# A change to a kernel

A Trainium2 kernel in raw Bass. Each change is traced through the code before it is run; then its result is given, and at the end why.

## The inputs

From the reference program:

~~~python
kernel_name = 'mk_xattn_ffn_d1_seqx_r4_d366f7'
~~~

The reference program's inputs, by name, type and shape:

~~~text
x: float32 [2, 1024, 256]
ctx_1024: float32 [2, 77, 256]
L0_xattn_ln_m_g: float32 [256]
L0_xattn_ln_m_b: float32 [256]
L0_xattn_ln_l_g: float32 [256]
L0_xattn_ln_l_b: float32 [256]
L0_xattn_Wq: float32 [256, 1024]
L0_xattn_Wkv: float32 [256, 2048]
L0_xattn_Wout: float32 [1024, 256]
L0_ffn_group_centroids: float32 [8, 256]
L0_ffn_expert_centroids: float32 [32, 256]
L0_ffn_bias: float32 [32]
L0_ffn_wg: float32 [32, 256, 512]
L0_ffn_wu: float32 [32, 256, 512]
L0_ffn_wd: float32 [32, 512, 256]
L0_ffn_sg: float32 [256, 512]
L0_ffn_su: float32 [256, 512]
L0_ffn_sd: float32 [512, 256]
~~~

## The kernel

This version passes the check below. Parts that the changes do not touch are left out, as marked.

~~~python
from contextlib import ExitStack
import concourse.bass as bass
from concourse import mybir
F32 = mybir.dt.float32
F32R = mybir.dt.float32r
I32 = mybir.dt.int32
U32 = mybir.dt.uint32
ALU = mybir.AluOpType
ACT = mybir.ActivationFunctionType
AX = mybir.AxisListType
P = 128
class Chain:
    def __init__(self, eng, sem):
        self.eng, self.sem, self.n = eng, sem, 0
# ... lines 15 to 19 left out
QUADS = 4
KEY_TILES = 9
TURNS = 8
TURNS_B = TURNS // 2
GROUPS = 4
GT = 4
LAST_D = QUADS - 1
LAST_T = TURNS - 1
FILLS = 5
SCATTERS = GT * 4
WPIECES = 3
HIDS = 4
MAX_STEPS = 6
KEY_PIECES = 3
# ... lines 34 to 38 left out
        pp = n // 2
# ... lines 40 to 60 left out
        after = {(0, 1): own_max[1:2],
                 (0, 4): own_max[4:5],
                 (0, 6): own_max[5:],
                 (0, 8): [own("row", d, 1), next_max[0], old("sum", prev)],
                 (1, 1): [],
                 (1, 2): [old("norm", prev), next_max[1]],
# ... lines 67 to 93 left out
def extra_events():
    extra = {}
    def put(block, h, kt, place, *events):
        extra.setdefault((block // QUADS, block % QUADS, h, kt), []).extend((place, ev) for ev in events)
# ... lines 98 to 101 left out
    def c(block, *events):
        put(block, 0, 5, "end", *events)
    def d(block, *events):
        put(block, 1, 8, "end", *events)
# ... lines 106 to 164 left out
    for i in range(SCATTERS):
# ... lines 166 to 177 stand in the diff
    before = [("w", 0), ("kv", 0), ("zn",), ("k", 0, 0), ("hi", "k", 0, 0, (0, 1)), ("q", 0, 0), ("kv", 1),
              ("lo", "k", 0, 0), ("hi", "q", 0, 0, (0, 1)), ("hi", "q", 0, 0, (2, 3)), ("zc",), ("k", 0, 2),
# ... lines 180 to 183 left out
    plan = [(ev, 0) for ev in before]
# ... lines 185 to 187 left out
    for T in range(TURNS):
        for slot in slots:
            more = extra.get((T,) + slot[0][0][1:], [])
# ... lines 191 to 198 stand in the diff
    end = [ev for slot in slots for ev, back in slot if back == 1]
    assert [ev[0] for ev in end] == ["av"] * 3 + ["sum", "norm", "out", "out"]
    scats = [[("scat", g, i) for i in range(SCATTERS)] for g in range(GROUPS)]
    av, total, norm, outs = end[:3], end[3], end[4], end[5:]
    def hidden(c, ht):
        return [("up", c, ht), ("silu", c, ht)] + ([("high", c, ht - 1)] if ht else []) + \
# ... lines 205 to 228 stand in the diff
    CT = ctx_in.shape[1]
    INNER = Wq.shape[1]
    DH = 64
    H = INNER // DH
    HP = H // 2
    DT = D // P
    QT_N = S // P
    NT = B * QT_N
    NTOK = B * S
    KEYS = S + CT
    KT_N = QT_N + 1
    G, E = group_c.shape[0], expert_c.shape[0]
    TOPG, TOPK = G // 2, 4
    PER_G = E // G
    HID = wg.shape[2]
    HT = HID // P
    CAP = max(1, int(NTOK / E * TOPK * 1.25))
    CAP_TILES = [(c, min(P, CAP - c)) for c in range(0, CAP, P)]
    CTL = len(CAP_TILES)
    SLOTS = E * CAP
    RW = D + 16
    TOK, GATES, IDS = D, D + 1, D + 1 + TOPK
    EPS = 1e-5
    GE = G + E
    FP = 64
    FJ = CAP // FP
    GTOK = GT * P
# ... lines 256 to 264 stand in the diff
            for i in range(4):
                JOB["y", ev[1], i] = jobs
                jobs += 1
        if ev[0] == "hi" and ev[4][-1] == (1 if ev[1] == "k" else 3):
            HI_N[ev[1:4], T] = len(HI_N) + 1
    PADS = jobs % 2
    TURNED_IN = [T for ev, T in PLAN if ev[0] == "turned" and ev[2] == DT - 1]
    J_EXPERT = jobs + PADS
    assert DT == 2 and KT_N == KEY_TILES and TOPG == TOPK and B == 2 and TURNS == HP and HT == HIDS
# ... lines 274 to 280 stand in the diff
    assert PIECE_W >= PIECE and PIECE_W % 2 == 1 and 2 * MAX_STEPS == 4 * KEY_PIECES and PIECE_W < 512
    ST_T = O_T * 2 * KT_N
    ADD_T = O_T * 2 * (KT_N - 1)
    xslots = nc.dram_tensor("x_slots", [SLOTS + NTOK * TOPK, RW], F32, kind="Internal").ap()
# ... lines 285 to 287 left out
    with ExitStack() as stack:
        def sb(name, shape, dt=F32):
            return stack.enter_context(nc.sbuf_tensor(name, shape, dt))
        def sem(name):
            return stack.enter_context(nc.semaphore(name))
        x_sb = sb("x_sb", [P, NT, D])
# ... lines 294 to 305 left out
        arena = sb("arena", [P, R_VALS + 2 * KT_N * P + DT * 3 * P + 6 * 512])
# ... lines 307 to 315 left out
        k1, k2 = [], []
# ... lines 317 to 319 left out
        q1, q2 = ([carve(S) for _ in range(2)] for _ in range(2))
# ... lines 321 to 338 left out
        hid_hi, hid_lo = (carve(HT * 512, "p (k n) -> p k n", k=HT) for _ in range(2))
        xe_hi, xe_lo = (carve(DT * CAP, "p (k n) -> p k n", k=DT) for _ in range(2))
# ... lines 341 to 343 left out
        xg, y_sb = ([carve(CTL * n, "p (c n) -> p c n", c=CTL) for _ in range(2)] for n in (RW, D))
        silu = [carve(512) for _ in range(2)]
# ... lines 346 to 348 left out
        hid32 = [arena[:, lo:lo + 512] for lo in at_hid]
        hT_hi, hT_lo = kvT_hi[:, :, 0:NTOK], kvT_lo[:, :, 0:NTOK]
# ... lines 351 to 365 left out
        sc = carve(GT * GE, "p (t g) -> p t g", t=GT)
        masked, chosen, before = (carve(GT * E, "p (t e) -> p t e", t=GT) for _ in range(3))
# ... lines 368 to 370 left out
        ident = sb("ident", [P, P])
# ... lines 372 to 376 left out
        cen = spare[0:GE, B * D:B * D + D]
# ... lines 378 to 388 left out
        piece_max = sb("piece_max", [P, 4, KEY_PIECES])
# ... lines 390 to 404 left out
        ROWK = [slice(0, DH), slice(DH, P)]
        OTHER = [slice(DH, P), slice(0, DH)]
        MROW = [slice(DH, DH + 4), slice(0, 4)]
        K2ROWS = [DH + 4, P]
        ps_m = stack.enter_context(nc.psum_tensor("ps_m", [P, 2, 512], F32))
        ps_st = stack.enter_context(nc.psum_tensor("ps_st", [P, 3, 512], F32))
# ... lines 411 to 416 stand in the diff
        small_in, wout_in, w_in = (sem(n) for n in ("small_in", "wout_in", "w_in"))
        init_out, xslots_out, final_out = (sem(n) for n in ("init_out", "xslots_out", "final_out"))
        fill_ready = sem("fill_ready")
        ew_in, down_in = ([sem(f"{name}{i}") for i in range(2)] for name in ("ew_in", "down_in"))
        rows_in = [sem(f"rows_in{i}") for i in range(2)]
# ... lines 422 to 425 left out
        dve_seq, act_seq, pool_seq = (sem(n) for n in ("dve_seq", "act_seq", "pool_seq"))
        pool_step = sem("pool_step")
        added = sem("added")
# ... lines 429 to 434 stand in the diff
        kv_split = [sem(f"kv_split{i}") for i in range(B)]
        w_hi_ready, w_split, pair_hi = (sem(n) for n in ("w_hi_ready", "w_split", "pair_hi"))
        max_ready, max_done, neg_done = sem("max_ready"), sem("max_done"), sem("neg_done")
        st_ready, exp_done = sem("st_ready"), sem("exp_done")
        o_ready, o_free, o_normed = (sem(n) for n in ("o_ready", "o_free", "o_normed"))
        h_ready, h_hi, chosen_ready, gate_in, gate_exp, slots_ready = (
            sem(n) for n in ("h_ready", "h_hi", "chosen_ready", "gate_in", "gate_exp", "slots_ready"))
        w_hi_done, w_lo_done, xe_hi_done = (sem(n) for n in ("w_hi_done", "w_lo_done", "xe_hi_done"))
        gu_ready, silu_done, gu_free = (sem(n) for n in ("gu_ready", "silu_done", "gu_free"))
        hid_hi_done, hid_done = sem("hid_hi_done"), sem("hid_done")
# ... lines 445 to 447 left out
        def exp_of(T, d, h, kt):
# ... lines 449 to 460 stand in the diff
        @block.sync
        def _(sp):
# ... lines 463 to 485 left out
            def load_down(slot, w):
# ... lines 487 to 492 stand in the diff
                    sp.wait_ge(pair_hi, max(HI_N[("k", pp, i), T] for i in range(3)))
# ... lines 494 to 506 left out
                if ev == ("wload", 0):
                    sp.wait_ge(o_ready, LAST_T * O_T + 2)
                    sp.dma_start(gate_up(shared_raw, 0), sg.rearrange("(k p) n -> p k n", p=P)).then_inc(ew_in[0], 16)
                if ev == ("wload", 1):
                    sp.wait_ge(w_lo_done, 1)
                    sp.dma_start(gate_up(shared_raw, 0), su.rearrange("(k p) n -> p k n", p=P)).then_inc(ew_in[0], 16)
                if ev == ("wload", 2):
                    job_filled(sp, JOB[("out", LAST_D - 1, 1), LAST_T])
                    sp.wait_ge(added, add_of(LAST_T, LAST_D, 0, 5))
                    load_down(0, sd.rearrange("(k p) n -> p k n", p=P))
                if ev[0] == "sum" and n > PLAN.index((("wload", 2), LAST_T)):
                    job_filled(sp, JOB[ev, T])
# ... lines 519 to 531 stand in the diff
                    sp.wait_ge(w_lo_done, turn * (2 * WPIECES) + par * WPIECES)
# ... lines 533 to 551 stand in the diff
                feed(1, i, True)
            sp.wait_ge(add_out, 16 * CTL * E)
# ... lines 554 to 557 left out
        def _(pool):
# ... lines 559 to 596 left out
            for ev, T in PLAN:
# ... lines 598 to 622 left out
                if kind == "wl" and ev[1] == 2:
# ... lines 624 to 629 stand in the diff
                        pool.wait_ge(slots_ready, g + 1)
# ... lines 631 to 654 left out
        def _(pe):
# ... lines 656 to 663 left out
            def product(ps, pairs):
                for n, (a, m) in enumerate(pairs):
                    mm = pe.matmul(ps, a, m, start=(n == 0), stop=(n == len(pairs) - 1))
                return mm
# ... lines 668 to 679 left out
            def down(slot, tiles, banks, g0, claim, done):
                d_h, d_l, d_raw = down_of(ws_hi[slot][2]), down_of(ws_lo[slot][2]), down_of(w_raw[slot][:, 2 * W:3 * W])
                order = [(k, c) for k in range(HT) for c in range(2)]
                order += [(k, c) for c in range(2, len(tiles)) for k in range(HT)]
                for k, c in order:
                    lo, rows = tiles[c]
                    if k == 0:
                        claim(c)
                    if c == 0:
                        pe.wait_ge(hid_done, g0 + k + 1 + 2)
                    if rows < P:
                        for h in range(2):
                            mm = pe.matmul(banks[c][ROWK[h], :], hid32[k][:, lo:lo + rows],
                                           d_raw[:, k, h * P:(h + 1) * P], start=(k == 0), stop=(k == HT - 1),
                                           skip_group_check=True)
                    else:
                        for n, (a, m) in enumerate(split_pairs(hid_hi[:, k, lo:lo + rows], hid_lo[:, k, lo:lo + rows],
                                                               d_h[:, k, :], d_l[:, k, :])):
                            mm = pe.matmul(banks[c], a, m, start=(k == 0 and n == 0), stop=(k == HT - 1 and n == 2))
                    if k == HT - 1:
                        mm.then_inc(done[c], 1)
            for ev, T in PLAN:
                kind, a = ev[0], ev[1] if len(ev) > 1 else None
# ... lines 703 to 710 stand in the diff
                        for b in range(B):
                            mm = pe.transpose(zc_bank[:, k, b * P:b * P + CT], zc_sb[:, b, k * P:(k + 1) * P],
                                              ident[0:CT, 0:CT])
                        mm.then_inc(zt_ready, 1)
                if kind == "zt":
                    pe.wait_ge(zs_ready, a + 1)
                    for k in range(DT):
# ... lines 718 to 724 stand in the diff
                    if kind == "k" and i == 0:
                        pe.wait_ge(w_split, 2 * T + pp + 1)
# ... lines 727 to 735 left out
                    if w == CT:
                        pairs = [(w_hp[:, k, c, :], kvT[:, k, lo:lo + w]) for k in range(DT)]
                    else:
# ... lines 739 to 745 stand in the diff
                        rows = P if t < QT_N else CT
# ... lines 747 to 753 stand in the diff
                    if h == 0 and i == 0:
                        pe.wait_ge(pair_hi, max([HI_N[("q", pp, d % 2), T]] + [HI_N[("k", pp, i_), T] for i_ in range(3)]))
# ... lines 756 to 773 stand in the diff
                    n = SCORES.index(ev)
                    rows = P if kt < QT_N else CT
# ... lines 776 to 804 left out
                if kind == "sum":
                    pe.wait_ge(added, add_of(T, a, 1, KT_N - 1))
# ... lines 807 to 817 stand in the diff
                        pe.wait_ge(wout_in, 16)
                    for i in range(2):
# ... lines 820 to 845 stand in the diff
                    if ev[2] == 0:
# ... lines 847 to 860 stand in the diff
                    jj = J_EXPERT + par * DT + k
                    bank_free(pe, jj, turn * DT)
                    for c, (lo, rows) in enumerate(CAP_TILES):
                        mm = pe.transpose(ps_t[jj % 2][:, lo:lo + rows], xg[par][0:rows, c, k * P:(k + 1) * P],
                                          ident[0:rows, 0:rows])
                    mm.then_inc(job_ready[jj % 2], 1)
# ... lines 867 to 874 left out
            def expert_down(par, turn):
                pe.wait_ge(w_lo_done, turn * (2 * WPIECES) + (par + 2) * WPIECES)
                y0 = turn * (2 * CTL) + par * CTL
                down((par + 1) % 2, CAP_TILES,
# ... lines 879 to 885 stand in the diff
                expert_down(0, i)
# ... lines 887 to 894 left out
            expert_down(1, last)
# ... lines 896 to 905 stand in the diff
            def spread(src, sts, lo, n, rows=P):
# ... lines 907 to 1013 left out
                seq.wait()
# ... lines 1015 to 1023 stand in the diff
            def places_b(g):
# ... lines 1025 to 1051 left out
            roots_in = 6
            for ev, T in PLAN:
# ... lines 1054 to 1060 stand in the diff
                    dve.wait_ge(std_ready, 3)
# ... lines 1062 to 1088 left out
                if kind == "zs":
# ... lines 1090 to 1093 left out
                    dve.sem_inc(zs_ready, 1)
# ... lines 1095 to 1101 stand in the diff
                                                gb[:, 1, k:k + 1], ALU.mult, ALU.add)
# ... lines 1103 to 1109 left out
                if kind == "w":
                    dve.wait_ge(w_hi_ready, 2 * T + a + 1)
                    dve.tensor_tensor(w_lo[:, :, :, :], w_hp[:, :, 0:2, :], w_hi[:, :, :, :].bitcast(F32),
                                      ALU.subtract).then_inc(w_split, 1)
# ... lines 1114 to 1120 stand in the diff
                        if which == "k":
                            ins = dve.tensor_tensor(k1[pp][h][OTHER[h], lo:lo + w], bank[ROWK[h], 0:w],
                                                    k1[pp][h][ROWK[h], lo:lo + w].bitcast(F32), ALU.subtract)
                        else:
                            ins = dve.scalar_tensor_tensor(q2[h][ROWK[h], lo:lo + w], bank[ROWK[h], 0:w],
                                                           DH ** -0.5, q1[h][ROWK[h], lo:lo + w].bitcast(F32),
                                                           ALU.mult, ALU.subtract)
# ... lines 1128 to 1139 stand in the diff
                if kind == "row":
# ... lines 1141 to 1188 left out
                if kind == "low":
                    _, g, k = ev
# ... lines 1191 to 1204 stand in the diff
                if kind == "mask_a":
# ... lines 1206 to 1221 left out
                if kind == "places_a":
# ... lines 1223 to 1228 stand in the diff
                    dve.wait_ge(hid_done, n + 1)
# ... lines 1230 to 1236 stand in the diff
                    dve.tensor_tensor(ws_lo[0][a], shared_raw[0], ws_hi[0][a].bitcast(F32), ALU.subtract)\
                       .then_inc(w_lo_done, 1)
                if kind == "down":
                    for i in range(4):
# ... lines 1241 to 1248 stand in the diff
                    dve.tensor_tensor(ws_lo[1][a], w_raw[1][:, weights_lo_1], ws_hi[1][a].bitcast(F32),
# ... lines 1250 to 1256 stand in the diff
                                  ws_hi[slot][piece].bitcast(F32), ALU.subtract).then_inc(w_lo_done, 1)
            def hidden(g0, width, between=None):
                split = width // P * P
                def low(ht):
                    dve.wait_ge(hid_hi_done, g0 + ht + 1)
                    dve.tensor_tensor(hid_lo[:, ht, 0:split], hid32[ht][:, 0:split],
                                      hid_hi[:, ht, 0:split].bitcast(F32), ALU.subtract).then_inc(hid_done, 1)
                for ht in range(HT):
                    dve.wait_ge(hid_done, g0 + ht + 1)
                    dve.wait_ge(silu_done, g0 + ht + 1)
                    dve.tensor_tensor(hid32[ht][:, 0:width], silu[ht % 2][:, 0:width],
                                      ps_st[:, ht % 2, 0:width], ALU.mult).then_inc(gu_free, 1)
                    if ht:
                        low(ht - 1)
                    if between:
                        between(ht)
                low(HT - 1)
            def rows_lo(par, turn):
# ... lines 1275 to 1282 stand in the diff
                dve.wait_ge(ysb_free, e + 1)
                dve.tensor_copy(ids[:, par, 0:CTL - 1], xg[par][:, 0:CTL - 1, TOK]).then_inc(ids_done, 1)
# ... lines 1285 to 1291 left out
            def expert(par, turn, more=True):
# ... lines 1293 to 1296 left out
                if more:
# ... lines 1298 to 1304 stand in the diff
            expert(0, E // 2 - 1)
            expert(1, E // 2 - 1, False)
        @block.scalar
        def _(act):
# ... lines 1309 to 1330 left out
            for ev, T in PLAN:
# ... lines 1332 to 1338 stand in the diff
                        if k == 0:
# ... lines 1340 to 1372 left out
                if kind == "hi":
                    _, which, pp, i, parts = ev
                    jn = JOB[(which, pp, i), T]
                    lo, w = ((0, 512), (512, 512), (S, CT))[i]
                    job_filled(act, jn)
# ... lines 1378 to 1387 stand in the diff
                    t, n = ((0, 4), (4, 4), (8, 1))[ev[2]]
# ... lines 1389 to 1406 left out
                if kind == "ws":
# ... lines 1408 to 1412 left out
                    act.activation(ws_hi[0][a], raw, ACT.Copy).then_inc(w_hi_done, 1)
                if kind == "silu":
# ... lines 1415 to 1420 stand in the diff
                    if a == 0:
# ... lines 1422 to 1443 left out
            def rows_hi(par, turn):
# ... lines 1445 to 1451 stand in the diff
                        act.wait_ge(ew_in[par], turn * 32 + 64)
# ... lines 1453 to 1465 left out
                act.wait_ge(ysb_free, turn * 2 + par + 1)
# ... lines 1467 to 1473 stand in the diff
            expert(0, E // 2 - 1)
# ... lines 1475 to 1478 left out
def kernel(**inputs):
# ... lines 1480 to 1485 left out
    for name in _INS:
        a = _np.ascontiguousarray(inputs[name])
        arrays[f"in_{name}_dram"] = a
        args.append(nc.dram_tensor(f"in_{name}_dram", a.shape, _mybir.dt.from_np(a.dtype), kind="ExternalInput").ap())
# ... lines 1490 to 1493 left out
~~~

## The check

Each version is built for the chip and then run in the instruction-level simulator with its race detector on. The run must end, and the outputs must be finite and agree with the reference within bounds. A version can fail by a data race, a semaphore race, a deadlock, NaN or inf, wrong values, a read of memory that it has not written, or a refusal by the build. The simulator fills memory that was never written with NaN and refuses most reads of bytes that still belong to an earlier tile. The race detector takes semaphore waits and drains, with what follows from them, as order. Queue order serves between TensorE's matmuls and transposes, except in the row-tile case below; on another engine it does not order a compute instruction's write after an earlier compute instruction's read, whatever the distance. It also counts as data races, when nothing orders them, two engines on one PSUM bank and 32-partition quadrant, reads included; two matmuls from different row tiles of one tiling mode into one bank and quadrant; and two Pool instructions in which different Q7 cores both read or both write the same 16 partitions, the cores being counted from each operand's start partition. A wait on an engine's compute instruction covers its earlier compute instructions. Most reads of SBUF or PSUM bytes last written under another tensor's name are refused, padding included.

## Change 1, to the kernel above

~~~diff
--- before.py
+++ after.py
@@ -166,12 +166,13 @@
         put(24 + i // 4, *spots[i % 4], "end", ("scat", 0, i))
         put(28 + i // 4, *spots[i % 4], "end", ("scat", 1, i))
     put(30, 0, 6, "end", ("wload", 0))
-    put(30, 1, 7, "end", ("ws", 0))
-    c(31, ("wl", 0))
-    put(31, 0, 6, "end", ("wload", 1))
-    put(31, 1, 5, "end", ("ws", 1))
-    put(31, 1, 6, "end", ("wl", 1), ("wload", 2))
-    put(31, 1, 7, "end", ("stat_a", 2), ("stat_b", 2))
+    put(30, 1, 3, "end", ("ws", 0))
+    d(30, ("wl", 0))
+    put(31, 0, 0, "end", ("wload", 1))
+    put(31, 0, 5, "end", ("ws", 1))
+    put(31, 1, 1, "end", ("wl", 1))
+    put(31, 1, 5, "end", ("stat_a", 2))
+    put(31, 1, 6, "end", ("stat_b", 2), ("wload", 2))
     put(31, 1, 8, "end", ("root", 2))
     return extra
 def whole_plan():
@@ -191,8 +192,11 @@
             for n, (ev, back) in enumerate(slot):
                 place = "row" if ev[0] == "row" else "mid" if n == len(slot) - 1 else None
                 plan += [(new, T) for at, new in more if at == place]
-                if 0 <= T - back < TURNS:
+                late = (ev, T - back) == (("out", LAST_D - 1, 1), LAST_T)
+                if 0 <= T - back < TURNS and not late:
                     plan.append((ev, T - back))
+                    if (ev, T - back) == (("out", LAST_D - 1, 0), LAST_T):
+                        plan.append((("out", LAST_D - 1, 1), LAST_T))
                 elif T == 0 and ev[0] == "out":
                     plan.append((("cen", ev[2]), 0))
             plan += [(new, T) for at, new in more if at == "end"]
@@ -205,24 +209,28 @@
                [("hid", c, ht)] + ([("lowh", c, ht - 1)] if ht else [])
     def last(c):
         return [("high", c, HIDS - 1), ("lowh", c, HIDS - 1), ("down", c), ("accout", c)]
-    tail = av + [("up", 0, 0), ("norm_a", 2), ("norm_b", 2), total, ("silu", 0, 0), ("up", 0, 1), ("turned", 2, 0),
-                 ("turned", 2, 1), ("hid", 0, 0), norm, ("silu", 0, 1), ("low", 2, 0), ("low", 2, 1), ("hid", 0, 1),
-                 ("ws", 2), ("wl", 2), ("norm_c", 2), ("up", 0, 2), ("score", 2), ("scored", 2)] + outs
-    tail += [("silu", 0, 2), ("high", 0, 0), ("lowh", 0, 0), ("hid", 0, 2), ("stat_a", 3), ("stat_b", 3), ("root", 3),
-             ("high", 0, 1), ("lowh", 0, 1), ("top", 2), ("up", 0, 3), ("mask_a", 2), ("mask_b", 2), ("silu", 0, 3),
-             ("hid", 0, 3), ("high", 0, 2), ("lowh", 0, 2), ("norm_a", 3), ("norm_b", 3), ("best_a", 2), ("best_b", 2),
-             ("turned", 3, 0), ("turned", 3, 1), ("high", 0, 3), ("lowh", 0, 3), ("hot_a", 2), ("hot_b", 2),
-             ("hot_c", 2), ("gexp", 2), ("low", 3, 0), ("low", 3, 1), ("norm_c", 3), ("pos", 2), ("score", 3),
-             ("gates", 2), ("places_a", 2), ("places_b", 2), ("scored", 3)] + scats[2]
-    tail += [("down", 0), ("accout", 0)] + hidden(1, 0) + [("top", 3), ("mask_a", 3), ("mask_b", 3)] + hidden(1, 1)
-    tail += [("best_a", 3), ("best_b", 3), ("gexp", 3), ("hot_a", 3)] + hidden(1, 2) + [("hot_b", 3), ("hot_c", 3)]
-    tail += hidden(1, 3) + [("pos", 3), ("gates", 3), ("places_a", 3), ("places_b", 3)] + scats[3] + last(1)
-    tail += hidden(2, 0) + hidden(2, 1) + hidden(2, 2) + hidden(2, 3) + last(2)
+    tail = av + [("up", 0, 0), ("norm_a", 2), ("norm_b", 2), total, ("silu", 0, 0), ("hid", 0, 0), ("up", 0, 1),
+                 ("turned", 2, 0), ("turned", 2, 1), norm, ("silu", 0, 1), ("low", 2, 0), ("low", 2, 1), ("norm_c", 2),
+                 ("hid", 0, 1), ("up", 0, 2), ("score", 2)] + outs
+    tail += [("silu", 0, 2), ("high", 0, 0), ("lowh", 0, 0), ("scored", 2), ("hid", 0, 2), ("ws", 2), ("wl", 2),
+             ("stat_a", 3), ("stat_b", 3), ("up", 0, 3), ("root", 3), ("high", 0, 1), ("lowh", 0, 1), ("top", 2),
+             ("silu", 0, 3), ("high", 0, 2), ("lowh", 0, 2), ("hid", 0, 3), ("mask_a", 2), ("mask_b", 2),
+             ("high", 0, 3), ("lowh", 0, 3), ("best_a", 2), ("best_b", 2), ("down", 0), ("accout", 0), ("up", 1, 0),
+             ("norm_a", 3), ("norm_b", 3), ("silu", 1, 0), ("hid", 1, 0), ("turned", 3, 0), ("turned", 3, 1),
+             ("hot_a", 2), ("up", 1, 1), ("hot_b", 2), ("hot_c", 2), ("low", 3, 0), ("low", 3, 1), ("gexp", 2),
+             ("norm_c", 3), ("silu", 1, 1), ("high", 1, 0), ("hid", 1, 1), ("lowh", 1, 0), ("score", 3), ("pos", 2),
+             ("up", 1, 2), ("gates", 2), ("places_a", 2), ("places_b", 2)] + scats[2]
+    tail += [("silu", 1, 2), ("high", 1, 1), ("hid", 1, 2), ("lowh", 1, 1), ("up", 1, 3), ("scored", 3), ("top", 3),
+             ("silu", 1, 3), ("high", 1, 2), ("hid", 1, 3), ("lowh", 1, 2), ("mask_a", 3), ("mask_b", 3),
+             ("best_a", 3), ("best_b", 3)] + last(1) + [("hot_a", 3), ("hot_b", 3), ("hot_c", 3), ("gexp", 3)]
+    tail += hidden(2, 0) + hidden(2, 1) + [("pos", 3), ("gates", 3), ("places_a", 3), ("places_b", 3)] + scats[3]
+    tail += hidden(2, 2) + hidden(2, 3) + last(2)
     for ht in range(HIDS):
         tail += hidden(3, ht) + ([("ws1", ht)] if ht < WPIECES else [])
-    tail += last(3)
+    tail += last(3)[:-1] + [("feed",), ("erow", 0), ("erow", 1)] + last(3)[-1:]
     return plan + [(ev, LAST_T) for ev in tail]
-JOB_KINDS = ("k", "q", "v", "row", "sum", "out", "cen", "zt", "turned", "score", "pos")
+ROUTE_KINDS = ("turned", "score", "pos")
+JOB_KINDS = ("k", "q", "v", "row", "sum", "out", "cen", "zt", "erow") + ROUTE_KINDS
 def xattn_moe(nc, x, ctx_in, ln_m_g, ln_m_b, ln_l_g, ln_l_b, Wq, Wkv, Wout, group_c, expert_c, e_bias,
               wg, wu, wd, sg, su, sd, out):
     B, S, D = x.shape
@@ -256,9 +264,13 @@
     PLAN = whole_plan()
     SCORES = [ev for ev, T in PLAN if ev[0] == "st" and T == 0]
     JOB, HI_N = {}, {}
-    jobs = 0
+    ROUTE_RING = 1 << 20
+    jobs, route_jobs = 0, 0
     for ev, T in PLAN:
-        if ev[0] in JOB_KINDS:
+        if ev[0] in ROUTE_KINDS and ev[1] >= GROUPS // 2:
+            JOB[ev, T] = ROUTE_RING + route_jobs
+            route_jobs += 1
+        elif ev[0] in JOB_KINDS:
             JOB[ev, T] = jobs
             jobs += 1
         if ev[0] == "down":
@@ -274,7 +286,8 @@
     assert FJ == FILLS and FJ * FP == CAP and NT == GROUPS * GT
     NCHUNK = NTOK // 512
     O_T = QUADS
-    MAX_T = O_T * 2 * MAX_STEPS
+    MAX_H = 2 * MAX_STEPS
+    MAX_T = O_T * 2 * MAX_H
     NEG_T = O_T * 2
     PIECE = -(-(KEYS - 1) // KEY_PIECES) // 2 * 2
     PIECE_W = KEYS - (KEY_PIECES - 1) * PIECE
@@ -411,6 +424,7 @@
         ps_o = stack.enter_context(nc.psum_tensor("ps_o", [P, 512], F32))
         ps_t = [stack.enter_context(nc.psum_tensor(f"ps_t{i}", [P, 512], F32)) for i in range(2)]
         ey_bank = (ps_o, ps_st[:, 2, :])
+        route_bank = (ps_st[:, 2, :], ps_o[:, :])
         z_bank = [[ps_st[:, 0, :], ps_st[:, 1, :]], [ps_m[:, 0, :], ps_m[:, 1, :]]]
         zc_bank = ps_st[:, 2, :].rearrange("p (k n) -> p k n", k=DT)
         x_in = [sem(f"x_in{i}") for i in range(3)]
@@ -429,6 +443,8 @@
         consts, pair_consts = (sem(n) for n in ("consts", "pair_consts"))
         job_ready = [sem(f"job_ready{i}") for i in range(2)]
         job_free = [sem(f"job_free{i}") for i in range(2)]
+        route_ready = [sem(f"route_ready{i}") for i in range(2)]
+        route_free = [sem(f"route_free{i}") for i in range(2)]
         var_ready, std_ready, z_ready, zt_ready = (sem(n) for n in ("var_ready", "std_ready", "z_ready", "zt_ready"))
         cen_ready, zs_ready, kv_raw = (sem(n) for n in ("cen_ready", "zs_ready", "kv_raw"))
         kv_hi, ctx_ready = sem("kv_hi"), sem("ctx_ready")
@@ -449,12 +465,18 @@
             return T * ST_T + SCORES.index(("st", d, h, kt)) + 1 + 3
         def add_of(T, d, h, kt):
             return T * ADD_T + (d * 2 + h) * (KT_N - 1) + kt
+        def bank_of(j):
+            return route_bank[j % 2] if j >= ROUTE_RING else ps_t[j % 2][:, :]
+        def free_of(j):
+            return (route_free if j >= ROUTE_RING else job_free)[j % 2]
+        def ready_of(j):
+            return (route_ready if j >= ROUTE_RING else job_ready)[j % 2]
         def bank_free(eng, j, more=0):
-            eng.wait_ge(job_free[j % 2], j // 2 + 1 + more)
+            eng.wait_ge(free_of(j), j % ROUTE_RING // 2 + 1 + more)
         def job_done(eng, j, more=0):
-            eng.wait_ge(job_free[j % 2], j // 2 + 2 + more)
+            eng.wait_ge(free_of(j), j % ROUTE_RING // 2 + 2 + more)
         def job_filled(eng, j, more=0):
-            eng.wait_ge(job_ready[j % 2], j // 2 + 1 + more)
+            eng.wait_ge(ready_of(j), j % ROUTE_RING // 2 + 1 + more)
         def pair_of(T, pp):
             return 2 * (T % TURNS_B) + pp
         block = stack.enter_context(nc.Block())
@@ -487,6 +509,15 @@
                 sp.dma_start(down_of(w_raw[slot][:, 2 * W:3 * W]), w).then_inc(down_in[slot], 16)
             def of_expert(w, e):
                 return w[bass.ds(e, 1)].rearrange("o (k p) n -> p (o k) n", p=P)
+            def rows_of(par, e):
+                sp.dma_start(xg[par][:, 0:CTL - 1, :],
+                             xslots[bass.ds(e * CAP, (CTL - 1) * P), :].rearrange("(c p) d -> p c d", p=P))\
+                  .then_inc(rows_in[par], 16)
+                lo, rows = CAP_TILES[-1]
+                sp.dma_start(xg[par][0:rows, CTL - 1, :], xslots[bass.ds(e * CAP + lo, rows), :])\
+                  .then_inc(rows_in[par], 16)
+                sp.dma_start(xg[par][rows:P, CTL - 1, D:RW], xslots[bass.ds(e * CAP + lo, rows), D:RW])\
+                  .then_inc(rows_in[par], 16)
             for n, (ev, T) in enumerate(PLAN):
                 if ev[0] == "k" and ev[2] == 1 and (T or ev[1]):
                     pp = ev[1]
@@ -519,13 +550,15 @@
                     sp.wait_ge(added, add_of(LAST_T, LAST_D, 1, KT_N - 1))
                     load_weights(1, *(of_expert(w, 0) for w in (wg, wu)))
                     load_down(1, of_expert(wd, 0))
+                if ev[0] == "feed":
+                    sp.wait_ge(xslots_out, 16 * NT * TOPK)
+                    rows_of(0, 0)
                 if ev[0] == "accout":
                     c = ev[1]
                     for i in (2, 3):
                         job_done(sp, JOB["y", c, i])
                     sp.dma_start(acc[c * 512:(c + 1) * 512, :].rearrange("(t p) d -> p t d", p=P),
                                  x_sb[:, c * 4:c * 4 + 4, :]).then_inc(acc_in, 16)
-            sp.wait_ge(xslots_out, 16 * NT * TOPK)
             def feed(par, turn, weights):
                 e = turn * 2 + par
                 if weights:
@@ -533,19 +566,11 @@
                     load_weights((par + 1) % 2, *(of_expert(w, e) for w in (wg, wu)))
                 sp.wait_ge(job_ready[1], (J_EXPERT // 2 - 2 + 1) + e)
                 sp.wait_ge(ids_done, e * 3 + 3)
-                sp.dma_start(xg[par][:, 0:CTL - 1, :],
-                             xslots[bass.ds(e * CAP, (CTL - 1) * P), :].rearrange("(c p) d -> p c d", p=P))\
-                  .then_inc(rows_in[par], 16)
-                lo, rows = CAP_TILES[-1]
-                sp.dma_start(xg[par][0:rows, CTL - 1, :], xslots[bass.ds(e * CAP + lo, rows), :])\
-                  .then_inc(rows_in[par], 16)
-                sp.dma_start(xg[par][rows:P, CTL - 1, D:RW], xslots[bass.ds(e * CAP + lo, rows), D:RW])\
-                  .then_inc(rows_in[par], 16)
+                rows_of(par, e)
                 if weights:
                     if not isinstance(turn, int):
                         sp.wait_ge(ey_ready, (e - 1) * CTL)
                     load_down((par + 1) % 2, of_expert(wd, e))
-            feed(0, 0, False)
             feed(1, 0, True)
             with sp.Fori(1, E // 2) as i:
                 feed(0, i, True)
@@ -624,6 +649,11 @@
                     pool.wait_ge(w_hi_done, 3)
                     pool.tensor_tensor(ws_lo[0][2], w_raw[0][:, 2 * W:3 * W], ws_hi[0][2].bitcast(F32),
                                        ALU.subtract).then_inc(w_lo_done, 1)
+                if kind == "lowh" and ev[1] == 0:
+                    ht = ev[2]
+                    pool.wait_ge(hid_hi_done, ht + 1)
+                    pool.tensor_tensor(hid_lo[:, ht, :], hid32[ht][:, :], hid_hi[:, ht, :].bitcast(F32), ALU.subtract)\
+                        .then_inc(hid_done, 1)
                 if kind == "scat":
                     _, g, i = ev
                     if i == 0:
@@ -703,8 +733,10 @@
                 batch = T // TURNS_B
                 if (ev, T) in JOB:
                     jn = JOB[ev, T]
-                    bank = ps_t[jn % 2]
+                    bank = bank_of(jn)
                     bank_free(pe, jn)
+                    if jn == ROUTE_RING + 1:
+                        pe.wait_ge(o_free, TURNS * O_T + 1)
                 if kind == "zc":
                     pe.wait_ge(z_ready, 3)
                     for k in range(DT):
@@ -718,7 +750,7 @@
                         for t in range(2):
                             mm = pe.transpose(bank[:, (k * 2 + t) * P:(k * 2 + t + 1) * P],
                                               z_two[:, t, k * P:(k + 1) * P], ident[:, :])
-                    mm.then_inc(job_ready[jn % 2], 1)
+                    mm.then_inc(ready_of(jn), 1)
                 if kind in ("k", "q"):
                     pp, i = ev[1:]
                     lo, w = ((0, 512), (512, 512), (S, CT))[i]
@@ -739,7 +771,7 @@
                         pairs = [p for k in range(DT)
                                  for p in split_pairs(w_hi[:, k, c, :], w_lo[:, k, c, :],
                                                       kvT_hi[:, k, lo:lo + w], kvT_lo[:, k, lo:lo + w])]
-                    product(bank[:, 0:w], pairs).then_inc(job_ready[jn % 2], 1)
+                    product(bank[:, 0:w], pairs).then_inc(ready_of(jn), 1)
                 if kind == "v":
                     _, pp, i = ev
                     for s_, t in enumerate(((0, 1, 2, 3), (4, 5, 6, 7), (8,))[i]):
@@ -747,7 +779,7 @@
                         lo = batch * KEYS + t * P
                         mm = product(bank[0:rows, s_ * P:(s_ + 1) * P],
                                      [(kvT[:, k, lo:lo + rows], w_hp[:, k, 2, :]) for k in range(DT)])
-                    mm.then_inc(job_ready[jn % 2], 1)
+                    mm.then_inc(ready_of(jn), 1)
                 if kind == "max":
                     _, d, h, i = ev
                     pp = d // 2
@@ -756,18 +788,17 @@
                         if d % 2 == 0:
                             for job in last_on_bank(JOB[("k", pp, i_), T] for i_ in range(3)):
                                 job_done(pe, job)
-                    pe.wait_ge(max_done, T * MAX_T + (d * 2 + h) * MAX_STEPS + i + 1)
                     for bank_m, piece in enumerate((2 * i, 2 * i + 1)):
+                        pe.wait_ge(max_done, T * MAX_T + (d * 2 + h) * MAX_H + piece + 1)
                         c = d % 2 * 512 + piece // KEY_PIECES * P
                         lo = piece % KEY_PIECES * PIECE
-                        mm = pe.matmul(ps_m[:, bank_m, 0:PIECE_W + 1], q1[h][:, c:c + P], k1[pp][h][:, lo:lo + PIECE_W + 1],
-                                       start=True, stop=True)
-                    mm.then_inc(max_ready, 1)
+                        pe.matmul(ps_m[:, bank_m, 0:PIECE_W + 1], q1[h][:, c:c + P], k1[pp][h][:, lo:lo + PIECE_W + 1],
+                                  start=True, stop=True).then_inc(max_ready, 1)
                 if kind == "row":
                     _, d, h = ev
                     pe.wait_ge(neg_done, T * NEG_T + d * 2 + h + 1)
                     pe.matmul(bank[:, :], neg[h], ident4[:, :, :].rearrange("p a n -> p (a n)"),
-                              start=True, stop=True).then_inc(job_ready[jn % 2], 1)
+                              start=True, stop=True).then_inc(ready_of(jn), 1)
                 if kind == "st":
                     _, d, h, kt = ev
                     pp, c = d // 2, d % 2 * 512
@@ -807,11 +838,11 @@
                     for h in range(2):
                         mm = pe.matmul(bank[ROWK[h], :], ones[:, 0:DH], rowsum[:, a % 2, h, :],
                                        start=True, stop=True, skip_group_check=True)
-                    mm.then_inc(job_ready[jn % 2], 1)
+                    mm.then_inc(ready_of(jn), 1)
                 if kind == "cen":
                     pe.wait_ge(cen_ready, 1)
                     pe.transpose(bank[:, 0:GE], cen[:, a * P:(a + 1) * P], ident[0:GE, 0:GE])\
-                      .then_inc(job_ready[jn % 2], 1)
+                      .then_inc(ready_of(jn), 1)
                 if kind == "out":
                     pe.wait_ge(o_normed, T * O_T + a + 1)
                     if T == 0:
@@ -820,26 +851,26 @@
                         c = (ev[2] * 2 + i) * P
                         mm = pe.matmul(bank[:, i * D:(i + 1) * D], oT[:, c:c + P], wout_sb[:, pair_of(T, a // 2), :],
                                        start=True, stop=True)
-                    mm.then_inc(job_ready[jn % 2], 1)
+                    mm.then_inc(ready_of(jn), 1)
                 if kind == "turned":
                     pe.wait_ge(h_ready, a + 1)
                     for i in range(GT):
                         mm = pe.transpose(bank[:, i * P:(i + 1) * P], h_tile(a * GT + i)[:, ev[2] * P:(ev[2] + 1) * P],
                                           ident[:, :])
-                    mm.then_inc(job_ready[jn % 2], 1)
+                    mm.then_inc(ready_of(jn), 1)
                 if kind == "score":
                     pe.wait_ge(h_hi, DT * (a + 1))
                     for i in range(GT):
                         for k in range(DT):
                             mm = pe.matmul(bank[:, i * GE:(i + 1) * GE], hT[a][:, k, i * P:(i + 1) * P], cT[:, k, :],
                                            start=(k == 0), stop=(k == DT - 1))
-                    mm.then_inc(job_ready[jn % 2], 1)
+                    mm.then_inc(ready_of(jn), 1)
                 if kind == "pos":
                     pe.wait_ge(chosen_ready, a + 1)
                     pos = bank[:, 0:GT * E]
                     pe.matmul(pos, lower[:, :], chosen.rearrange("p t e -> p (t e)"), start=True, stop=False)
                     pe.matmul(pos, ones[:, :], before.rearrange("p t e -> p (t e)"), start=False, stop=True)\
-                      .then_inc(job_ready[jn % 2], 1)
+                      .then_inc(ready_of(jn), 1)
                 if kind == "up":
                     if a == 0:
                         pe.wait_ge(w_lo_done, 2)
@@ -847,14 +878,20 @@
                         job_done(pe, JOB[("turned", a, DT - 1), TURNED_IN[a]])
                     up(0, 512, ev[2], lambda k: hT_hi[:, k, a * 512:(a + 1) * 512],
                        lambda k: hT_lo[:, k, a * 512:(a + 1) * 512], a * HT)
+                if kind == "erow":
+                    if a == 0:
+                        pe.wait_ge(rows_in[0], 48)
+                    for c, (lo, rows) in enumerate(CAP_TILES):
+                        mm = pe.transpose(bank[:, lo:lo + rows], xg[0][0:rows, c, a * P:(a + 1) * P], ident[0:rows, 0:rows])
+                    mm.then_inc(ready_of(jn), 1)
                 if kind == "down":
                     y = [JOB["y", a, i] for i in range(4)]
                     pe.wait_ge(w_lo_done, WPIECES)
-                    down(0, [(i * P, P) for i in range(4)], [ps_t[jn % 2][:, 0:D] for jn in y], a * HT,
-                         lambda i: bank_free(pe, y[i]), [job_ready[jn % 2] for jn in y])
+                    down(0, [(i * P, P) for i in range(4)], [bank_of(jn)[:, 0:D] for jn in y], a * HT,
+                         lambda i: bank_free(pe, y[i]), [ready_of(jn) for jn in y])
             for jn in range(J_EXPERT - PADS, J_EXPERT):
                 bank_free(pe, jn)
-                pe.sem_inc(job_ready[jn % 2], 1)
+                pe.sem_inc(ready_of(jn), 1)
             def turn_rows(par, turn):
                 pe.wait_ge(rows_in[par], turn * 48 + 48)
                 for k in range(DT):
@@ -879,7 +916,6 @@
                      [ey_bank[(par * CTL + c) % 2][:, 0:P if c == CTL - 1 else D] for c in range(CTL)],
                      NCHUNK * HT + turn * (2 * HT) + par * HT,
                      lambda c: pe.wait_ge(ysb_ready, y0 + c + 1), [ey_ready] * CTL)
-            turn_rows(0, 0)
             with pe.Fori(0, E // 2 - 1) as i:
                 expert_up(0, i)
                 turn_rows(1, i)
@@ -896,10 +932,10 @@
         @block.vector
         def _(dve):
             seq = Chain(dve, dve_seq)
-            for s in job_free:
+            for s in job_free + route_free:
                 dve.sem_inc(s, 1)
             dve.sem_inc(o_free, 1)
-            dve.sem_inc(max_done, 1)
+            dve.sem_inc(max_done, 2)
             dve.sem_inc(gu_free, 2)
             dve.sem_inc(ids_done, 6)
             dve.sem_inc(hid_done, 2)
@@ -1015,9 +1051,9 @@
             def places_a(g, jn):
                 h = group(g)
                 job_filled(dve, jn)
-                pos = ps_t[jn % 2][:, 0:GT * E].rearrange("p (t e) -> p t e", t=GT)
+                pos = bank_of(jn)[:, 0:GT * E].rearrange("p (t e) -> p t e", t=GT)
                 dve.tensor_tensor(picked[g], onehot[g], pos.unsqueeze(2).broadcast_to([P, GT, TOPK, E]), ALU.mult)\
-                   .then_inc(job_free[jn % 2], 1)
+                   .then_inc(free_of(jn), 1)
                 job_done(dve, jn)
                 seq.done(dve.tensor_reduce(pos_of[:, :, :], picked[g], AX.X, ALU.add))
                 seq.wait()
@@ -1054,7 +1090,7 @@
                 kind, a = ev[0], ev[1] if len(ev) > 1 else None
                 if (ev, T) in JOB:
                     jn = JOB[ev, T]
-                    bank, free = ps_t[jn % 2], job_free[jn % 2]
+                    bank, free = bank_of(jn), free_of(jn)
                 if kind == "kv":
                     split_kv(a)
                 if kind == "zn":
@@ -1095,7 +1131,7 @@
                 if kind == "ze":
                     c = slice(KEYS + a * 256, KEYS + (a + 1) * 256)
                     jn = JOB[("zt", a), T]
-                    bank, free = ps_t[jn % 2], job_free[jn % 2]
+                    bank, free = bank_of(jn), free_of(jn)
                     job_filled(dve, jn)
                     for k in range(DT):
                         ins = dve.tensor_scalar(kvT[:, k, c], bank[:, k * 256:(k + 1) * 256], gb[:, 0, k:k + 1],
@@ -1114,7 +1150,7 @@
                 if kind == "lo":
                     _, which, pp, i = ev
                     jn = JOB[ev[1:], T]
-                    bank, free = ps_t[jn % 2], job_free[jn % 2]
+                    bank, free = bank_of(jn), free_of(jn)
                     lo, w = ((0, 512), (512, 512), (S, CT))[i]
                     dve.wait_ge(pair_hi, HI_N[ev[1:], T])
                     for h in range(2):
@@ -1128,12 +1164,13 @@
                     ins.then_inc(free, 1)
                 if kind == "max":
                     _, d, h, i = ev
-                    dve.wait_ge(max_ready, T * MAX_T + (d * 2 + h) * MAX_STEPS + i + 1)
-                    dve.tensor_reduce(piece_max[:, :, :].rearrange("p a k -> p (a k)")[:, 2 * i:2 * i + 2],
-                                      ps_m[:, :, 0:PIECE_W], AX.X, ALU.max).then_inc(max_done, 1)
+                    for bank_m, piece in enumerate((2 * i, 2 * i + 1)):
+                        dve.wait_ge(max_ready, T * MAX_T + (d * 2 + h) * MAX_H + piece + 1)
+                        dve.tensor_reduce(piece_max[:, piece // KEY_PIECES, piece % KEY_PIECES:piece % KEY_PIECES + 1],
+                                          ps_m[:, bank_m, 0:PIECE_W], AX.X, ALU.max).then_inc(max_done, 1)
                 if kind == "neg":
                     _, d, h = ev
-                    dve.wait_ge(max_done, T * MAX_T + (d * 2 + h + 1) * MAX_STEPS + 1)
+                    dve.wait_ge(max_done, T * MAX_T + (d * 2 + h + 1) * MAX_H + 2)
                     c = MROW[h].start
                     dve.tensor_reduce(neg[h][:, c:c + 4], piece_max[:, :, :], AX.X, ALU.max, negate=True)\
                        .then_inc(neg_done, 1)
@@ -1191,14 +1228,14 @@
                     jn = JOB[("turned", g, k), T]
                     c = slice(g * GTOK, (g + 1) * GTOK)
                     dve.wait_ge(h_hi, g * DT + k + 1)
-                    dve.tensor_tensor(hT_lo[:, k, c], ps_t[jn % 2][:, :], hT_hi[:, k, c].bitcast(F32), ALU.subtract)\
-                       .then_inc(job_free[jn % 2], 1)
+                    dve.tensor_tensor(hT_lo[:, k, c], bank_of(jn)[:, :], hT_hi[:, k, c].bitcast(F32), ALU.subtract)\
+                       .then_inc(free_of(jn), 1)
                 if kind == "scored":
                     jn = JOB[("score", a), T]
                     job_filled(dve, jn)
-                    dve.tensor_tensor(sc, ps_t[jn % 2][:, 0:GT * GE].rearrange("p (t g) -> p t g", t=GT),
+                    dve.tensor_tensor(sc, bank_of(jn)[:, 0:GT * GE].rearrange("p (t g) -> p t g", t=GT),
                                       ssq[:, group(a)].unsqueeze(2).broadcast_to([P, GT, GE]), ALU.mult)\
-                       .then_inc(job_free[jn % 2], 1)
+                       .then_inc(free_of(jn), 1)
                 if kind == "top":
                     job_done(dve, JOB[("score", a), T])
                     top4(a, sc, G)
@@ -1223,6 +1260,10 @@
                     places_a(a, JOB[("pos", a), T])
                 if kind == "places_b":
                     places_b(a)
+                if kind == "erow":
+                    dve.wait_ge(xe_hi_done, a + 1)
+                    dve.tensor_tensor(xe_lo[:, a, :], bank[:, 0:CAP], xe_hi[:, a, :].bitcast(F32), ALU.subtract)\
+                       .then_inc(free, 1)
                 if kind == "hid":
                     n = a * HT + ev[2]
                     ht = ev[2]
@@ -1230,7 +1271,7 @@
                     dve.wait_ge(silu_done, n + 1)
                     dve.tensor_tensor(hid32[ht][:, :], silu[ht % 2][:, :], ps_st[:, ht % 2, :], ALU.mult)\
                        .then_inc(gu_free, 1)
-                if kind == "lowh":
+                if kind == "lowh" and a:
                     low_hid(a * HT + ev[2])
                 if kind == "wl" and a < 2:
                     dve.wait_ge(w_hi_done, a + 1)
@@ -1241,8 +1282,8 @@
                         jn = JOB["y", a, i]
                         job_filled(dve, jn)
                         t = a * GT + i
-                        dve.tensor_tensor(x_sb[:, t, :], ps_t[jn % 2][:, 0:D], x_sb[:, t, :], ALU.add)\
-                           .then_inc(job_free[jn % 2], 1)
+                        dve.tensor_tensor(x_sb[:, t, :], bank_of(jn)[:, 0:D], x_sb[:, t, :], ALU.add)\
+                           .then_inc(free_of(jn), 1)
                 if kind == "ws1":
                     weights_lo_1 = slice(a * W, (a + 1) * W)
                     dve.wait_ge(w_hi_done, WPIECES + a + 1)
@@ -1250,7 +1291,7 @@
                                       ALU.subtract).then_inc(w_lo_done, 1)
             for jn in range(J_EXPERT - PADS, J_EXPERT):
                 job_filled(dve, jn)
-                dve.sem_inc(job_free[jn % 2], 1)
+                dve.sem_inc(free_of(jn), 1)
             def weights_lo(slot, idx, piece):
                 dve.wait_ge(w_hi_done, idx + 1)
                 dve.tensor_tensor(ws_lo[slot][piece], w_raw[slot][:, piece * W:(piece + 1) * W],
@@ -1275,8 +1316,8 @@
                 for k in range(DT):
                     jn = J_EXPERT + par * DT + k
                     dve.wait_ge(xe_hi_done, turn * (2 * DT) + par * DT + k + 1)
-                    dve.tensor_tensor(xe_lo[:, k, :], ps_t[jn % 2][:, 0:CAP], xe_hi[:, k, :].bitcast(F32),
-                                      ALU.subtract).then_inc(job_free[jn % 2], 1)
+                    dve.tensor_tensor(xe_lo[:, k, :], bank_of(jn)[:, 0:CAP], xe_hi[:, k, :].bitcast(F32),
+                                      ALU.subtract).then_inc(free_of(jn), 1)
             def slot_gates(par, turn):
                 e = turn * 2 + par
                 dve.wait_ge(rows_in[par], turn * 48 + 48)
@@ -1298,7 +1339,6 @@
                     rows_lo((par + 1) % 2, turn + par)
                     for piece in range(2, WPIECES):
                         weights_lo(par, n + piece, piece)
-            rows_lo(0, 0)
             with dve.Fori(0, E // 2 - 1) as i:
                 expert(0, i)
                 expert(1, i)
@@ -1332,7 +1372,7 @@
                 kind, a = ev[0], ev[1] if len(ev) > 1 else None
                 if (ev, T) in JOB:
                     jn = JOB[ev, T]
-                    bank, free = ps_t[jn % 2], job_free[jn % 2]
+                    bank, free = bank_of(jn), free_of(jn)
                 if kind == "kv":
                     for k in (1, 0):
                         act.wait_ge(zt_ready, a * DT + k + 1)
@@ -1378,10 +1418,10 @@
                     for part in parts:
                         h = part % 2
                         if which == "k":
-                            ins = act.activation(k1[pp][h][ROWK[h], lo:lo + w], ps_t[jn % 2][ROWK[h], 0:w], ACT.Copy)
+                            ins = act.activation(k1[pp][h][ROWK[h], lo:lo + w], bank_of(jn)[ROWK[h], 0:w], ACT.Copy)
                         else:
                             ins = act.activation(q1[h][(ROWK if part < 2 else OTHER)[h], lo:lo + w],
-                                                 ps_t[jn % 2][ROWK[h], 0:w], ACT.Copy, scale=DH ** -0.5)
+                                                 bank_of(jn)[ROWK[h], 0:w], ACT.Copy, scale=DH ** -0.5)
                     if parts[-1] == (1 if which == "k" else 3):
                         ins.then_inc(pair_hi, 1)
                 if kind == "v":
@@ -1415,6 +1455,9 @@
                     n, ht = a * HT + ev[2], ev[2]
                     act.wait_ge(gu_ready, n + 1)
                     act.activation(silu[ht % 2][:, :], ps_m[:, ht % 2, :], ACT.Silu).then_inc(silu_done, 1)
+                if kind == "erow":
+                    job_filled(act, jn)
+                    act.activation(xe_hi[:, a, :], bank[:, 0:CAP], ACT.Copy).then_inc(xe_hi_done, 1)
                 if kind == "high":
                     high_hid(a * HT + ev[2])
                 if kind == "ws1":
@@ -1445,7 +1488,7 @@
                 for k in range(DT):
                     jn = J_EXPERT + par * DT + k
                     job_filled(act, jn, turn * DT)
-                    act.activation(xe_hi[:, k, :], ps_t[jn % 2][:, 0:CAP], ACT.Copy).then_inc(xe_hi_done, 1)
+                    act.activation(xe_hi[:, k, :], bank_of(jn)[:, 0:CAP], ACT.Copy).then_inc(xe_hi_done, 1)
             def expert(par, turn, more=True):
                 def first_pieces(ht):
                     if ht == 0:
@@ -1467,7 +1510,6 @@
                 act.wait_ge(ids_done, (turn * 2 + par) * 3 + 9)
                 for c in range(CTL):
                     y_out(c)
-            rows_hi(0, 0)
             with act.Fori(0, E // 2 - 1) as i:
                 expert(0, i)
                 expert(1, i)
~~~

### Trace

1. The diff in order.
- extra_events: ws/wl/wload/stat for the shared expert move to earlier slots.
- whole_plan: `out(2,1)` of the last turn moves to just behind `out(2,0)`. The tail is reordered, and `feed`, `erow 0`, `erow 1` go before the last `accout`.
- JOB_KINDS gains `erow`. `turned/score/pos` of groups 2 and 3 get a second ring (`ROUTE_RING + route_jobs`).
- MAX_H = 12 gives counts per piece on `max_ready`/`max_done`.
- `route_bank` is ps_st bank 2 and ps_o; new semaphores are `route_ready` and `route_free`; helpers are `bank_of/free_of/ready_of`.
- SP: `rows_of` is factored out, `feed` issues `rows_of(0, 0)`, and `feed(0, 0, False)` is removed.
- Pool: `lowh` of chunk 0.
- PE: o_free wait at route job 1, per-piece max matmuls, `erow` transposes, `turn_rows(0, 0)` removed.
- DVE: initial increments, per-piece reduces, `erow`, `rows_lo(0, 0)` removed.
- ACT: `erow`, `rows_hi(0, 0)` removed.

2. Max pieces. Does a matmul reuse a ps_m bank still being reduced? `max_done` starts at 2 and piece p waits for p + 1. Pieces 0 and 1 pass at once; piece 2 needs 3, the reduce of piece 0 on the same bank; piece 11 needs 12, the reduce of piece 9. The next half starts at 12 + 1 = 13, which needs 11 reduces, the last on piece 10 in bank 0. `neg` waits for 12 + 2 = 14, all twelve. PE writes one bank while DVE reads the other. The output column `[piece // 3, piece % 3]` equals the old flat index. Closed.

3. Route ring. The order is turned(2,0)=r0, turned(2,1)=r1, score2=r2, turned(3,0)=r3, turned(3,1)=r4, score3=r5, pos2=r6, pos3=r7. `ROUTE_RING` is even, so parity and `j % ROUTE_RING // 2` are right, and `route_free` starts at 1. r0 writes ps_st bank 2 after the three final `av` events; whether their wait covers the last exp read is in omitted lines. r1 writes ps_o after `o_free >= 33`, which is one initial increment plus 32. `norm` stands after `turned(2,1)` in the plan. Whichever engine releases ps_o, norm needs `sum`, already issued on PE, so nothing circular is seen. The releasing line is omitted.

4. hid_done now has two engines incrementing it. Can Pool and DVE increments meet the same wait? Initial value 2; Pool's four chunk-0 increments make 3 to 6. DVE's first later increment is lowh(1,0), placed after hid(1,1), whose wait is n + 1 = 6 with n = 5. All Pool increments are therefore in before DVE gives the seventh. PE's `down` waits for 3 to 6 are met only by Pool. That wait closes the suspicion. Pool touches SBUF only, so the operands are legal.

5. hid buffers on chunk 1. hid(1,0) waits for 5 before rewriting hid32[0], which covers Pool's lowh(0,0) read. The DVE `down(0)` event precedes lowh(1,0), and its `job_filled` covers PE's reads of hid_lo. No conflict here.

6. Weight moves. `wload 1` waits `w_lo_done >= 1`, the DVE pass over the first raw weights, so shared_raw is free. Pool's `wl 2` waits `w_hi_done >= 3`; ACT's ws 2 now follows silu(0,2), which follows up(0,0), which waited `w_lo_done >= 2`. The third increment is thus ordered after the first two. The arena overlap of ws_hi/ws_lo with attention buffers is in omitted lines. The slot of `out(2,0)` relative to `stat_a` at (31,1,5) is omitted too.

7. Early rows of expert 0. `rows_of(0, 0)` keeps `xslots_out >= 16 * NT * TOPK`. The dropped `ids_done >= 3` is met by the initial 6. The dropped `job_ready[1]` wait could matter for xg[0]'s arena bytes, whose sharing is not printed. PE's `erow 0` waits `rows_in[0] >= 48`, the three DMAs at 16 each, as the Trainium skill's DMA page asks: only the full count means that the data landed. ACT gives xe_hi_done 1 and 2, and DVE consumes 1 and 2. The next `rows_lo(1, 0)` wants 0 + 2 + 0 + 1 = 3, which fits.

8. Job numbers after the removal. `erow` is in JOB_KINDS, so both erow jobs advance `jobs`, and the unchanged `J_EXPERT = jobs + PADS` counts them. Let J = J_EXPERT, which is even. After the plan and any pad, each ps_t bank has had J/2 jobs: `job_free` = 1 + J/2 and `job_ready` = J/2.

9. Formerly expert 0's rows were jobs J and J+1 through `turn_rows(0, 0)`: `bank_free(J)` asked J/2 + 1, exactly available, and left J/2 + 2. That call is gone, and its replacements sit below J. Is the next caller renumbered? The first loop trip does `expert_up(0, 0)`, then `turn_rows(1, 0)` with `jj = J_EXPERT + par * DT + k` = J+2, J+3 and `bank_free(pe, jj, turn * DT)` with more = 0. The wait is (J+2)//2 + 1 = J/2 + 2. Only J/2 + 1 is there.

10. Can another increment supply the missing one? `job_free` is raised by DVE on reading an expert job. After the pads the remaining source is `rows_lo(1, 0)`, which waits `xe_hi_done >= 3`. ACT raises that in `rows_hi(1, 0)` after `job_filled(J+2)`, asking `job_ready >= J/2 + 2`, which PE raises only after its blocked wait. Pads cannot help: with PADS = 1 the pad merely fills job J-1, already inside J/2. With a numeric J = 100: job_free stands at 51 on each bank and PE wants 52. ACT wants job_ready 52 while it stands at 50.

11. Later indices confirm it. Turn 1, par 0 asks J/2 + 1 + 2 = J/2 + 3, the old numbering that presumes jobs J and J+1 ran. The SP line `(J_EXPERT // 2 - 2 + 1) + e` is unchanged too; for e = 1 it asks J/2, which is met, so SP does not rescue PE.

12. Weighing. The arena overlaps and the stat placement stay possible but rest on unseen lines. The stuck wait is certain on every schedule, since the missing count belongs to a job that nobody issues. The forecast is a hang at the start of the expert loop.

Verdict before the run: it deadlocks (chance of passing: 5 in 100).

### Result

The version failed with a data race.

~~~text
RaceCondition: Single-core race (core 0)
WRITE(arena) without proper synchronization with prior op READ(arena) which is PE instruction #3511, but this WRITE is only synchronized with PE instructions through #3504. The current op is SDMA packets on HWDGE queue of SP (qSPDynamicHW) engines 0,1,2,3,4,5,6,7,8,9,10,11,12,13,14,15 (#102 on engine 0).
Prior Instruction I-8141 :  PE Matmult wait:S[exp_done]>=575 out=[dt.float32@ps_o_set:[[512, 64], [1, 512]]] in=[dt.float32@arena_set+2048:[[15360, 128], [1, 512]], dt.float32@arena_set+10880:[[15360, 128], [1, 64]]] start_tensor_calc=False stop_tensor_calc=False tile_size=(128, 64) tile_position=(0, 0) 
Current Instruction I-193 :  SP DMACopy wait:S[added]>=501 out=[dt.float32@arena_set+2048:[[15360, 128], [256, 4], [1, 256]]] in=[dt.float32@in_L0_ffn_sd_dram_set:[[256, 128], [32768, 4], [1, 256]]] queue=qSPDynamicHW mode=Copy oob_is_err=True cce_op=AluOpType.bypass single_packet=False ant_dge_precooked=True  update:S[down_in0]+=16
~~~

## Trying a fix

The write is `load_down(0, ...)` of `("wload", 2)`: 501 is `add_of(LAST_T, LAST_D, 0, 5)`, 448 + 48 + 5. The read is likely the first head's matmul of `av` for key tile 4: 575 is 504 + 67 + 4, index 67 being d 3, h 1, kt 4. The PE half of SP's guard was `job_filled` on `out(2,1)`, a marker behind those reads until `late` pulled it forward; it now reaches only PE #3504, not #3511. One repair is a PE count after the last read of arena 2048 to 3071. `o_ready` at `TURNS * O_T`, likely raised by the last `av`, gives one and leaves the move alone. Steps 9 and 10 also hold: with `erow` counted, `J_EXPERT` must drop by `DT`, since expert 1 uses `J_EXPERT + DT`; the pad ranges follow.

~~~diff
--- before.py
+++ after.py
@@ -282,5 +282,5 @@
     PADS = jobs % 2
     TURNED_IN = [T for ev, T in PLAN if ev[0] == "turned" and ev[2] == DT - 1]
-    J_EXPERT = jobs + PADS
+    J_EXPERT = jobs + PADS - DT
     assert DT == 2 and KT_N == KEY_TILES and TOPG == TOPK and B == 2 and TURNS == HP and HT == HIDS
     assert FJ == FILLS and FJ * FP == CAP and NT == GROUPS * GT
@@ -543,5 +543,5 @@
                     sp.dma_start(gate_up(shared_raw, 0), su.rearrange("(k p) n -> p k n", p=P)).then_inc(ew_in[0], 16)
                 if ev == ("wload", 2):
-                    job_filled(sp, JOB[("out", LAST_D - 1, 1), LAST_T])
+                    sp.wait_ge(o_ready, TURNS * O_T)
                     sp.wait_ge(added, add_of(LAST_T, LAST_D, 0, 5))
                     load_down(0, sd.rearrange("(k p) n -> p k n", p=P))
@@ -890,5 +890,5 @@
                     down(0, [(i * P, P) for i in range(4)], [bank_of(jn)[:, 0:D] for jn in y], a * HT,
                          lambda i: bank_free(pe, y[i]), [ready_of(jn) for jn in y])
-            for jn in range(J_EXPERT - PADS, J_EXPERT):
+            for jn in range(jobs, jobs + PADS):
                 bank_free(pe, jn)
                 pe.sem_inc(ready_of(jn), 1)
@@ -1290,5 +1290,5 @@
                     dve.tensor_tensor(ws_lo[1][a], w_raw[1][:, weights_lo_1], ws_hi[1][a].bitcast(F32),
                                       ALU.subtract).then_inc(w_lo_done, 1)
-            for jn in range(J_EXPERT - PADS, J_EXPERT):
+            for jn in range(jobs, jobs + PADS):
                 job_filled(dve, jn)
                 dve.sem_inc(free_of(jn), 1)
~~~

The last `o_ready` count follows every `av` read, while the kept `added` wait covers Pool; nothing before that count needs the down weights, so no cycle is seen. With `J_EXPERT` back at its old value, expert 1's first job asks exactly the count that the `erow` jobs leave, and the third expert's feed waits for `erow` 1. The remaining risk is the early `rows_of(0, 0)`, whose arena bytes may still be in use, and other moved events on unprinted lines. Chance of passing: 72 in 100.

The patched version passed the check.

The patched version passed; it was not run on a chip. The run confirms the two mends together, not either alone: no run showed the hang, so the `J_EXPERT` hunk rests on the count. The load fault is cured. The new wait likely covers `av` events past key tile 5 too, a little more order than the load needs. `J_EXPERT` is not back at its old value, as the try has it: the eight route jobs of groups 2 and 3 also left this ring, so it stands eight lower. What is restored is that the two `erow` jobs are no longer counted below the base. The pad ranges change nothing if `PADS` is 0. That the last `av` raises `o_ready` is a guess at left-out lines.

## Why change 1 failed

The deciding rule comes from the check: a wait on an engine's compute instruction covers its earlier compute instructions, and nothing issued after it. Before the change the unchanged wait served because `out(2,1)` stood in a later slot of the turn, behind the reads.

On a chip nothing holds the DMA back either: the Trainium skill's architecture page calls unsynchronised access to one memory a real hazard, so the matmul could read sd weights.

For the job numbers, a wait for at least a count passes only if that many increments are issued, so jobs moved from the expert code into the plan must not also be counted in the base from which the expert jobs are numbered, since `J_EXPERT + par * DT` already leaves room for them.

The trace in hindsight. Step 6 went wrong. It checked "`wload 1`" and "`wl 2`" but never opened the wait of `("wload", 2)`, although step 1 had listed the moved `out(2,1)`. In effect it took a wait left unchanged to cover the same work still. Asking which PE reads lie between the job's old place and its new one would have raised the race. The carve lines behind the arena overlap are not printed; only the message shows it.

Step 1 is also wrong that the wloads move to earlier slots: only `("wload", 1)` does. `("wload", 0)` stays at (30, 0, 6) and `("wload", 2)` at (31, 1, 6), so for the racing load it is the awaited job that moved, not the load.

Step 12 ranked the hang first, but this load is issued before the expert loop.

The hang of steps 8 to 11 holds by the code, but no run reached it: the first stopped at the race, and the patched version mended both at once.

To carry over. When a plan change moves a job earlier, find every wait on that job's completion, the unchanged lines included. For each, list the reads and writes that were covered only because the job used to be issued after them.
